# A change to a kernel

A Trainium2 kernel in raw Bass. Each change is traced through the code before it is run; then its result is given, and at the end why.

## The inputs

From the reference program:

~~~python
kernel_name = 'mk_gnn_preln_d4_gnn_r32_f25be0'
~~~

The reference program's inputs, by name, type and shape:

~~~text
x: float32 [50000, 64]
src: int32 [50000]
dst: int32 [50000]
edge_attr_64: float32 [50000, 64]
L0_gnn_W_self0: float32 [64, 64]
L0_gnn_W_neigh0: float32 [64, 64]
L0_gnn_b0: float32 [64]
L0_gnn_W_self1: float32 [64, 64]
L0_gnn_W_neigh1: float32 [64, 64]
L0_gnn_b1: float32 [64]
L1_gnn_l1_wq: float32 [64, 128]
L1_gnn_l1_bq: float32 [128]
L1_gnn_l1_wk: float32 [64, 128]
L1_gnn_l1_bk: float32 [128]
L1_gnn_l1_wv: float32 [64, 128]
L1_gnn_l1_bv: float32 [128]
L1_gnn_l1_ws: float32 [64, 64]
L1_gnn_l1_bs: float32 [64]
L1_gnn_l2_wq: float32 [64, 128]
L1_gnn_l2_bq: float32 [128]
L1_gnn_l2_wk: float32 [64, 128]
L1_gnn_l2_bk: float32 [128]
L1_gnn_l2_wv: float32 [64, 128]
L1_gnn_l2_bv: float32 [128]
L1_gnn_l2_ws: float32 [64, 64]
L1_gnn_l2_bs: float32 [64]
L2_gnn_W1: float32 [128, 64]
L2_gnn_b1: float32 [128]
L2_gnn_W2: float32 [128, 128]
L2_gnn_b2: float32 [128]
L2_gnn_W3: float32 [64, 128]
L2_gnn_b3: float32 [64]
L3_gnn_W_m1: float32 [192, 64]
L3_gnn_b_m1: float32 [64]
L3_gnn_W_m2: float32 [64, 64]
L3_gnn_b_m2: float32 [64]
L3_gnn_W_u1: float32 [64, 64]
L3_gnn_b_u1: float32 [64]
L3_gnn_W_u2: float32 [64, 64]
L3_gnn_b_u2: float32 [64]
L3_gnn_ln_gamma: float32 [64]
L3_gnn_ln_beta: float32 [64]
~~~

## The kernel

This version passes the check below. Parts that the changes do not touch are left out, as marked.

~~~python
import concourse.bass as bass
from concourse import mybir
from contextlib import ExitStack
N = 50000
E = 50000
D = 64
DH = 128
NT = 100
W = 128
T = N // NT
G = 5
GROUPS = T // G
HI, LO = 20, 25
HB = 8
CH = 125
EPAD = 391 * W + W
PADDST = 1 << 20
BIG = 1.0e30
FLOOR = -1.0e29
F32 = mybir.dt.float32
BF16 = mybir.dt.bfloat16
I32 = mybir.dt.int32
ALU = mybir.AluOpType
ACT = mybir.ActivationFunctionType
AX = mybir.AxisListType.X
LN = "red cen sq var ln rstd nrm "
CONV = ("oh he tr_h ht tr_o oht mm_g gt exp_g prod dot tr_a fwd seg sub exp tr_p wm agg den rec state_in state tr ct mm ")
PASS_STAGES = {
# ... lines 29 to 39 left out
NAMES = sorted({n for v in PASS_STAGES.values() for n in v.split()})
LOADS = {0: "x", 1: "idx hs", 2: "idx hs x", 3: "idx hs flag", 4: "idx hs flag x", 5: "idx hs", 6: "idx hs",
         7: "idx hs x", 8: "idx hs ea hr x"}
STORES = {0: "a", 1: "a", 2: "a b", 3: "a", 4: "a b", 5: "a", 6: "a", 7: "a b c", 8: "b"}
EDGE_PASSES = range(1, 9)
SKEWED = (3, 4, 8)
def rank(table, p, name):
    return sum(name in table[q].split() for q in range(p))
def start(p, name):
    return 2 + (GROUPS + 2 * (name == "oh")) * rank(PASS_STAGES, p, name)
def done(p, name, g, par):
    return g + (start(p, name) + par + 1)
def before(p, name, g, par):
    return g + (start(p, name) + par - 1)
def ended(table, p, name, per):
    return per * (GROUPS // 2) * rank(table, p + 1, name)
def loaded(p, name, g):
    return 8 * g + (8 * GROUPS * rank(LOADS, p, name) + 16)
def gathered_at(p, g):
    return 8 * G * g + (8 * G * GROUPS * (p - 1) + 32 * G)
def gathered_before(p, g):
    return 8 * G * g + (8 * G * GROUPS * (p - 1) + 16 * G)
def stored_before(p, name, g):
    return 8 * g + (8 * GROUPS * rank(STORES, p, name) + 16)
def build(nc, a, out):
    ctx = ExitStack()
    with ctx:
        ctx.enter_context(nc.allow_non_contiguous_dma(reason="short index columns and biases"))
        def sb(name, shape, dt=F32):
            return ctx.enter_context(nc.sbuf_tensor(name, shape, dt))
        def sem(name):
            return ctx.enter_context(nc.semaphore(name))
        def dram(name, shape, dt=F32):
            return nc.dram_tensor(name, shape, dt, kind="Internal").ap()
# ... lines 74 to 84 left out
        def tiles_of(table):
            return table.rearrange("(t p) f -> p t f", p=NT)
# ... lines 87 to 92 left out
        ident = sb("ident", [128, 128])
# ... lines 94 to 130 left out
        m65 = sb("m65", [128, 2, G, 65])
# ... lines 132 to 140 left out
        w0, w1, w2, w3 = (sb(f"w{k}", [NT, 2, G, D]) for k in range(4))
# ... lines 142 to 146 left out
        pr = sb("pr", [128, 2, G, 2, 65])
        al = sb("al", [128, 2, 2 * G])
        rowm = sb("rowm", [2 * G, 2, 4, W])
        flags = sb("flags", [2 * G, 2, 2, W])
# ... lines 151 to 189 left out
        P = ctx.enter_context(nc.psum_tensor("psum_all", [128, 8 * 512], F32))
        def pb(k, cols=512, off=0):
            return P[:, k * 512 + off:k * 512 + off + cols]
        def tiles(x, f):
            return x.rearrange("p (u f) -> p u f", f=f)
        IN_BANKS = ((0, 3), (3, G))
        def of_bank(k, part, rows):
            u0, u1 = IN_BANKS[part]
            return pb(k + part, (u1 - u0) * 130)[0:rows, :].rearrange("p (u h f) -> p u h f", h=2, f=65)
        def of_tile(k, u):
            return pb(k + u // 3, 130, (u % 3) * 130)
        S = {n: sem(f"st_{n}") for n in NAMES}
        L = {n: [sem(f"loaded_{n}{par}") for par in range(2)] for n in ("idx", "hs", "hr", "x", "flag", "ea")}
        ST = {n: [sem(f"stored_{n}{par}") for par in range(2)] for n in "abc"}
        gathered = [sem(f"gathered{par}") for par in range(2)]
# ... lines 205 to 229 left out
        SELF = {1: Ht[0], 2: Ht[1], 3: Ht[2], 4: Ht[3], 5: Ht[4], 6: Ht[5], 7: Ht[6], 8: Ht[7]}
        TABLE = dict(SELF)
        TABLE[8] = Ht[8]
        XIN = {0: a["x"], 2: a["x"], 4: X1, 7: X2, 8: X3}
        OUTA = {p: Ht[p] for p in range(8)}
        OUTB = {2: X1, 4: X2, 7: X3, 8: out}
        OUTC = {7: Ht[8]}
        def pass_written(eng, p):
            for n in STORES[p].split():
                for par in range(2):
                    eng.wait_ge(ST[n][par], 16 + ended(STORES, p, n, 16))
        def hold(eng):
            eng.sem_inc(held, 1)
        XSTEPS = {1: (1, 11), 2: (0, 8), 3: (7, 39), 4: (7, 39), 5: (0, 8), 6: (0, 8), 7: (0, 8), 8: (0, 18)}
        def further(eng, p, xb, xmaxc, body, prepare=None):
            first, each = XSTEPS[p]
            hold(eng)
            with eng.If(xmaxc > W):
                if prepare is not None:
                    prepare()
                    hold(eng)
                if first:
                    eng.reg_add(xb, xb, first)
                with eng.Fori(W, xmaxc, W) as j:
                    body(j)
                    hold(eng)
                    eng.reg_add(xb, xb, each)
        def skewed(eng, half, tails):
            def job(par, i):
                return par, i, i * 2
            half(job(0, 0), None, None)
            half(job(1, 0), job(0, 0), None)
            with eng.Fori(0, GROUPS // 2 - 1) as i:
                half(job(0, i + 1), job(1, i), job(0, i) if tails else None)
                half(job(1, i + 1), job(0, i + 1), job(1, i) if tails else None)
            last = GROUPS // 2 - 1
            half(None, job(1, last), job(0, last) if tails else None)
            if tails:
                half(None, None, job(1, last))
        def at(eng, xb, k):
            return eng.snap(xb, min_val=1, max_val=1 << 30) + k
# ... lines 271 to 373 left out
                def late(par, g):
                    tile0 = bass.ds(g * G + par * G, G)
                    if "hr" in names:
                        sp.wait_ge(S["pre"], before(p, "pre", g, par))
                        sp.dma_start(tiles(hsb[:, par, 0:G * D], D), tiles_of(SELF[p])[:, tile0, :]).then_inc(L["hr"][par], 16)
                    if "x" in names:
                        reader = "cen" if p == 0 else "xadd"
                        sp.wait_ge(S[reader], before(p, reader, g, par))
                        sp.dma_start(xres[:, par, :, :], tiles_of(XIN[p])[:, tile0, :]).then_inc(L["x"][par], 16)
# ... lines 383 to 436 left out
            def const(ins):
                nonlocal k
                k += 1
                ins.then_inc(pool_c, 1)
                pool.wait_ge(pool_c, k)
# ... lines 442 to 490 left out
                def gather(par, g):
                    pool.wait_ge(L["idx"][par], loaded(p, "idx", g))
                    pool.wait_ge(S[reader], before(p, reader, g, par))
                    hold(pool)
                    for u in range(G):
                        pool.indirect_dma_start(rows[:, par, u, 0:width], None, table,
                                                bass.IndirectOffsetOnAxis(ap=nidx[:, par, u:u + 1], axis=0))\
                            .then_inc(gathered[par], 16)
                def windows(par, i):
                    xmaxc = pool.value_load(maxc[0:1, bass.ds(i, 1)], min_val=0, max_val=E)
                    def body(j):
                        pool.wait_ge(baton[p], at(pool, xb, 1))
                        hold(pool)
                        for u in range(G):
                            pool.indirect_dma_start(xrows[:, u, 0:width], None, table,
                                                    bass.IndirectOffsetOnAxis(ap=xsrc[:, u:u + 1], axis=0))\
                                .then_inc(x_g, 16)
                        pool.reg_add(xg, xg, 16 * G)
                        pool.wait_ge(x_g, pool.snap(xg, min_val=1, max_val=1 << 30))
                        pool.sem_inc(baton[p], 1)
# ... lines 511 to 527 left out
        def _(pe):
# ... lines 529 to 571 left out
            def turn_onehots(q, onehot):
                for u in range(G):
                    ins = turn(pb(q + 2 + u // 4, W, (u % 4) * W)[0:NT, :], onehot[:, u, :], ident[:, :])
                return ins
            def node_to_edge(q, par):
                for u in range(G):
                    ins = mm(of_tile(q + 2, u), ohT[:, par, u * W:(u + 1) * W],
                             gS[:, par, u * 130:(u + 1) * 130], start=True, stop=True)
                return ins
            def weighted_sums(q, par, onehot):
                for u in range(G):
                    ins = mm(of_tile(q + 2, u)[0:NT, :], onehot[:, u, :], pr[:, par, u, :, :].rearrange("p h f -> p (h f)"),
                             start=True, stop=True)
                return ins
            def turn_rows(q, par, flag_rows):
                turn(pb(q, 2 * G), rowm[:, par, 1, :], ident[0:2 * G, 0:2 * G])
                return turn(pb(q, 2 * G, 16), flag_rows, ident[0:2 * G, 0:2 * G])
            def pick(q, onehot):
                for k in range(2):
                    for h in range(2):
                        for u in range(G):
                            c = h * G + u
                            ins = mm(pb(q, 1, 32 + 16 * k + c)[0:NT, :], onehot[:, u, :], xcol[:, 1 - k, c:c + 1],
                                     start=True, stop=True)
                return ins
            def turn_features(q, e):
                for u in range(G):
                    ins = turn(pb(q + 2 + u // 4, W, (u % 4) * W)[0:D, :], e[:, u, :], ident[:, :])
                return ins
            def messages(q, par, rows):
                mm(pb(q + 1, G * D), ident[:, :], rows[:, :, 0:D], start=True, stop=False)
                for u in range(G):
                    o = pb(q + 1, D, u * D)
                    mm(o, ohT[:, par, u * W:(u + 1) * W], ysb[:, par, u * D:(u + 1) * D], start=False, stop=False)
                    ins = mm(o, eT[:, par, u * W:(u + 1) * W], m1w[0:D, 2, :], start=False, stop=u == G - 1)
                return ins
            def message_sums(q, par, onehot):
                for u in range(G):
                    ins = mm(pb(q, 65, u * 65)[0:NT, :], onehot[:, u, :], sg[:, par, u, :], start=True, stop=True)
                return ins
            def conv_half(p, front, back, tail):
                l = p - 3
                end = "out" if p == 3 else "xadd"
                def need(name, job):
                    pe.wait_ge(S[name], done(p, name, job[2], job[0]))
                def freed(name, job):
                    pe.wait_ge(S[name], before(p, name, job[2], job[0]))
                f = 4 * front[0] if front else None
                if front:
                    par = front[0]
                    need("he", front)
                    pe.wait_ge(L["hs"][par], loaded(p, "hs", front[2]))
                    freed("ct", front)
                    freed(end, front)
                    hold(pe)
                    for u in range(G):
                        ins = turn(pb(f, NT, u * NT)[0:66, :], hs66[:, par, u, :], ident[0:NT, 0:NT])
                    ins.then_inc(S["tr_h"], 1)
                if back:
                    par = back[0]
                    need("dot", back)
                    turn(pb(4 * par, W)[0:2 * G, :], al[:, par, :], ident[:, :]).then_inc(S["tr_a"], 1)
                if front:
                    par = front[0]
                    need("oh", front)
                    freed("den", front)
                    freed("state_in", front)
                    turn_onehots(f, oh[:, par, :, :]).then_inc(S["tr_o"], 1)
                    need("ht", front)
                    for u in range(G):
                        ins = mm(of_tile(f, u)[0:NT, :], hT[:, par, u * NT:(u + 1) * NT],
                                 qk[:, l, :, :].rearrange("p h f -> p (h f)"), start=True, stop=True)
                    ins.then_inc(S["mm_g"], 1)
                if back:
                    par = back[0]
                    need("exp", back)
                    hold(pe)
                    turn(pb(4 * par + 1, 2 * G), rowm[:, par, 3, :], ident[0:2 * G, 0:2 * G]).then_inc(S["tr_p"], 1)
                if front:
                    need("gt", front)
                    need("oht", front)
                    node_to_edge(f, front[0]).then_inc(S["exp_g"], 1)
                if back:
                    par, i, g = back
                    q = 4 * par
                    xmaxc = pe.value_load(maxc[0:1, bass.ds(i, 1)], min_val=0, max_val=E)
                    need("wm", back)
                    weighted_sums(q, par, oh[:, par, :, :]).then_inc(S["agg"], 1)
                    if True:
                        def prepare():
                            pe.wait_ge(baton[p], at(pe, xb, 1))
                            hold(pe)
                            turn_rows(q, par, flags[:, par, 1, :]).then_inc(baton[p], 1)
                            pe.wait_ge(baton[p], at(pe, xb, 4))
                            hold(pe)
                            pick(q, oh[:, par, :, :]).then_inc(baton[p], 1)
                        def body(j):
# ... lines 669 to 672 left out
                            hold(pe)
                            node_to_edge(q, par).then_inc(baton[p], 1)
                            pe.wait_ge(baton[p], at(pe, xb, 13))
                            hold(pe)
                            turn(pb(q, W)[0:2 * G, :], al[:, par, :], ident[:, :]).then_inc(baton[p], 1)
                            pe.wait_ge(baton[p], at(pe, xb, 18))
                            hold(pe)
                            turn(pb(q + 1, 2 * G), rowm[:, par, 3, :], ident[0:2 * G, 0:2 * G])\
                                .then_inc(baton[p], 1)
                            pe.wait_ge(baton[p], at(pe, xb, 20))
                            hold(pe)
                            weighted_sums(q, par, xoh).then_inc(baton[p], 1)
                            hold(pe)
                            turn_rows(q, par, xflag[:, 1, :]).then_inc(baton[p], 1)
                            pe.wait_ge(baton[p], at(pe, xb, 24))
                            hold(pe)
                            pick(q, xoh).then_inc(baton[p], 1)
                        further(pe, p, xb, xmaxc, body, prepare)
                    need("state", back)
                    for u in range(G):
                        ins = turn(pb(q, NT, u * NT), c128[:, par, u, :], ident[0:NT, 0:NT])
                    ins.then_inc(S["tr"], 1)
                    need("ct", back)
                    for u in range(G):
                        cols = slice(u * NT, (u + 1) * NT)
                        o = pb(q + 1, D, u * D)[0:NT, :]
                        mm(o, ctb[:, par, cols], vw[:, l, :], start=True, stop=False)
                        ins = mm(o, hT[:, par, cols], sw[:, l, :], start=False, stop=True)
                    ins.then_inc(S["mm"], 1)
            def message_half(p, front, back, tail):
                def need(name, job):
                    pe.wait_ge(S[name], done(p, name, job[2], job[0]))
                def freed(name, job):
                    pe.wait_ge(S[name], before(p, name, job[2], job[0]))
                if front:
                    par = front[0]
                    f = 4 * par
                    pe.wait_ge(L["hs"][par], loaded(p, "hs", front[2]))
                    freed("pre", front)
                    for u in range(G):
# ... lines 713 to 751 left out
                if front:
                    par = front[0]
                    pe.wait_ge(L["ea"][par], 5 * loaded(p, "ea", front[2]))
                    need("oht", front)
                    hold(pe)
# ... lines 757 to 762 left out
                if front:
                    par = front[0]
                    pe.wait_ge(gathered[par], gathered_at(p, front[2]))
                    need("yt", front)
                    need("et", front)
                    messages(f, par, m65[:, par, :, :]).then_inc(S["mm_z"], 1)
                if back:
                    par = back[0]
# ... lines 771 to 775 left out
            for p in range(1, NPASS):
# ... lines 777 to 782 left out
                with pe.Fori(0, GROUPS // 2) as i:
                    g = i * 2
                    xmaxc = pe.value_load(maxc[0:1, bass.ds(i, 1)], min_val=0, max_val=E)
                    def need(name, par):
                        pe.wait_ge(S[name], done(p, name, g, par))
                    def freed(name, par):
                        pe.wait_ge(S[name], before(p, name, g, par))
# ... lines 790 to 792 left out
                        def sums_of(par, onehot, m, add):
                            q = 4 * par
                            for u in range(G):
                                c = u * width
                                ins = mm(pb(q + c // 512, width, c % 512)[0:NT, :], onehot[:, u, :], m[:, u, 0:width],
                                         start=not add, stop=not add or u == G - 1 or (c + width) % 512 == 0)
                            return ins
# ... lines 800 to 811 left out
                            def body(j):
                                pe.wait_ge(baton[p], at(pe, xb, 5))
                                hold(pe)
                                sums_of(par, xoh, xrows, False).then_inc(baton[p], 1)
# ... lines 816 to 853 left out
                    elif p == 6:
# ... lines 855 to 860 left out
                        for par in range(2):
                            need("ct", par)
                            freed("relu", par)
                            mm(pb(4 * par + 3, G * NT), g2t[:, :], ctb[:, par, :], start=True, stop=True).then_inc(S["mm"], 1)
                        for par in range(2):
                            need("relu", par)
# ... lines 867 to 887 left out
        def _(act):
# ... lines 889 to 891 left out
            for n in "abc":
                for par in range(2):
                    act.dma_start(prime_d[:, :], ident[0:16, 0:16]).then_inc(ST[n][par], 16)
                    act.wait_ge(ST[n][par], 16)
            for n in ACT_STAGES.split():
# ... lines 897 to 900 left out
            def conv_half(p, front, back, tail):
                def need(name, job):
                    act.wait_ge(S[name], done(p, name, job[2], job[0]))
                def store(name, job, buf, producer, table):
                    need(producer, job)
                    act.dma_start(tiles_of(table)[:, bass.ds(job[2] * G + job[0] * G, G), :], buf).then_inc(ST[name][job[0]], 16)
                if front:
                    par = front[0]
                    need("tr_h", front)
                    fn(hT[:, par, :], pb(4 * par, G * NT)[0:66, :], ACT.Copy).then_inc(S["ht"], 1)
                if tail:
                    par = tail[0]
                    need("cen", tail)
                    fn(w1[:, par, :, :], w0[:, par, :, :], ACT.Square).then_inc(S["sq"], 1)
                if front:
                    par = front[0]
                    need("tr_o", front)
                    fn(ohT[:, par, :], P[0:NT, (4 * par + 2) * 512:(4 * par + 2) * 512 + G * W], ACT.Copy).then_inc(S["oht"], 1)
                if back:
                    par = back[0]
                    need("sub", back)
                    fn(rowm[:, par, 3, :], rowm[:, par, 2, :], ACT.Exp).then_inc(S["exp"], 1)
                if front:
                    par = front[0]
                    need("mm_g", front)
                    fn(gS[:, par, 0:390], pb(4 * par, 390)[0:NT, :], ACT.Copy)
                    fn(gS[:, par, 390:650], pb(4 * par + 1, 260)[0:NT, :], ACT.Copy).then_inc(S["gt"], 1)
                if tail:
                    par = tail[0]
                    need("var", tail)
                    fn(small[:, par, 2, 0:G], small[:, par, 1, 0:G], ACT.Ln, bias=epsc[0:NT, 0:1], scale=1.0 / D)\
                        .then_inc(S["ln"], 1)
                    need("ln", tail)
                    fn(small[:, par, 3, 0:G], small[:, par, 2, 0:G], ACT.Exp, scale=-0.5).then_inc(S["rstd"], 1)
                if back:
                    par, i, g = back
                    xmaxc = act.value_load(maxc[0:1, bass.ds(i, 1)], min_val=0, max_val=E)
                    if True:
                        def body(j):
                            act.wait_ge(baton[p], at(act, xb, 9))
                            fn(ohT[:, par, :], P[0:NT, (4 * par + 2) * 512:(4 * par + 2) * 512 + G * W], ACT.Copy)\
                                .then_inc(baton[p], 1)
                            act.wait_ge(baton[p], at(act, xb, 17))
                            fn(rowm[:, par, 3, :], rowm[:, par, 2, :], ACT.Exp).then_inc(baton[p], 1)
                            act.wait_ge(baton[p], at(act, xb, 31))
                            fn(xs[:, 3:5, :], xs[:, 3:5, :], ACT.Exp).then_inc(baton[p], 1)
                        further(act, p, xb, xmaxc, body)
                    need("tr", back)
                    fn(ctb[:, par, :], pb(4 * par, G * NT), ACT.Copy).then_inc(S["ct"], 1)
                if tail:
                    store("a", tail, w3[:, tail[0], :, :], "nrm", OUTA[p])
                if back and p == 3:
                    need("mm", back)
                    act.wait_ge(ST["a"][par], stored_before(p, "a", g))
                    fn(w3[:, par, :, :], tiles(pb(4 * par + 1, G * D)[0:NT, :], D), ACT.Copy).then_inc(S["out"], 1)
                    store("a", back, w3[:, par, :, :], "out", OUTA[p])
                if back and p == 4:
                    store("b", back, w2[:, par, :, :], "xadd", OUTB[p])
            def message_half(p, front, back, tail):
                def need(name, job):
                    act.wait_ge(S[name], done(p, name, job[2], job[0]))
                if front:
                    par = front[0]
                    need("tr_h", front)
                    fn(hT[0:65, par, :], pb(4 * par, G * NT)[0:65, :], ACT.Copy).then_inc(S["ht"], 1)
                if tail:
                    par = tail[0]
                    need("cen", tail)
                    fn(w1[:, par, :, :], w0[:, par, :, :], ACT.Square).then_inc(S["sq"], 1)
                if back:
                    par, i, g = back
                    xmaxc = act.value_load(maxc[0:1, bass.ds(i, 1)], min_val=0, max_val=E)
                    if True:
                        def body(j):
# ... lines 975 to 982 left out
                            act.wait_ge(baton[p], at(act, xb, 11))
                            fn(z1[:, par, :], z1[:, par, :], ACT.Exp, scale=-1.0).then_inc(baton[p], 1)
                            act.wait_ge(baton[p], at(act, xb, 12))
                            fn(z2[:, par, :], z1[:, par, :], ACT.Ln, bias=epsc[:, 1:2]).then_inc(baton[p], 1)
                            act.wait_ge(baton[p], at(act, xb, 14))
                            fn(z1[:, par, :], z2[:, par, :], ACT.Exp).then_inc(baton[p], 1)
                        further(act, p, xb, xmaxc, body)
                if front:
                    par = front[0]
                    need("tr_o", front)
                    fn(ohT[:, par, :], P[0:NT, (4 * par + 2) * 512:(4 * par + 2) * 512 + G * W], ACT.Copy).then_inc(S["oht"], 1)
                if back:
                    par = back[0]
# ... lines 996 to 1001 left out
                if tail:
# ... lines 1003 to 1006 left out
                    need("ln", tail)
                    fn(small[:, par, 3, 0:G], small[:, par, 2, 0:G], ACT.Exp, scale=-0.5).then_inc(S["rstd"], 1)
                if front:
                    par = front[0]
                    need("tr_e", front)
                    fn(eT[:, par, :], P[0:D, (4 * par + 2) * 512:(4 * par + 2) * 512 + G * W], ACT.Copy).then_inc(S["et"], 1)
                if back:
# ... lines 1014 to 1016 left out
                    need("uabs", back)
                    fn(ue[:, par, :], ue[:, par, :], ACT.Exp, scale=-1.0).then_inc(S["u1"], 1)
                    need("u1", back)
                    fn(ue[:, par, :], ue[:, par, :], ACT.Ln, bias=epsc[0:D, 1:2]).then_inc(S["u2"], 1)
# ... lines 1021 to 1024 left out
                if back:
                    par = back[0]
                    need("ulsig", back)
                    fn(ue[:, par, :], ue[:, par, :], ACT.Exp).then_inc(S["u3"], 1)
                if front:
                    par = front[0]
                    need("abs", front)
                    fn(z1[:, par, :], z1[:, par, :], ACT.Exp, scale=-1.0).then_inc(S["e1"], 1)
                    need("e1", front)
                    fn(z2[:, par, :], z1[:, par, :], ACT.Ln, bias=epsc[:, 1:2]).then_inc(S["e2"], 1)
# ... lines 1035 to 1057 left out
                    def need(name, par):
                        act.wait_ge(S[name], done(p, name, g, par))
                    def freed(name, par):
                        act.wait_ge(S[name], before(p, name, g, par))
                    def store(name, par, buf, producer, table):
                        need(producer, par)
                        act.dma_start(tiles_of(table)[:, bass.ds(g * G + par * G, G), :], buf).then_inc(ST[name][par], 16)
# ... lines 1065 to 1118 left out
        def _(dve):
            v = nc.vector
            k = 0
            def step(ins):
                nonlocal k
                k += 1
                ins.then_inc(s_dve, 1)
                dve.wait_ge(s_dve, k)
            def split(x, q, r, by):
                step(v.tensor_scalar(q[:, :], x[:, :], 1.0 / by, None, ALU.mult))
                step(v.tensor_copy(dwork[:, :], q[:, :]))
                step(v.tensor_copy(q[:, :], dwork[:, :]))
                step(v.scalar_tensor_tensor(r[:, :], q[:, :], -float(by), x[:, :], ALU.mult, ALU.add))
                step(v.tensor_scalar(c1[:, :], r[:, :], 0.0, None, ALU.is_lt))
                step(v.tensor_tensor(q[:, :], q[:, :], c1[:, :], ALU.subtract))
                step(v.scalar_tensor_tensor(r[:, :], c1[:, :], float(by), r[:, :], ALU.mult, ALU.add))
                step(v.tensor_scalar(c1[:, :], r[:, :], float(by), None, ALU.is_ge))
                step(v.tensor_tensor(q[:, :], q[:, :], c1[:, :], ALU.add))
                step(v.scalar_tensor_tensor(r[:, :], c1[:, :], -float(by), r[:, :], ALU.mult, ALU.add))
# ... lines 1138 to 1158 left out
            dve.wait_ge(s_load, 16 * N_WEIGHT_LOADS)
            v.tensor_tensor(swrow[0:1, :, :], bvrow[0:1, :, 0, :], bvrow[0:1, :, 1, :], ALU.add).then_inc(s_sw, 1)
            dve.wait_ge(s_sw, 1)
            v.tensor_scalar(swrow[0:1, :, :], swrow[0:1, :, :], 0.5, None, ALU.mult).then_inc(w_dve, 1)
# ... lines 1163 to 1200 left out
            def by_node(table, tile0, f):
                return table[:, tile0].unsqueeze(2).broadcast_to([NT, G, f])
            def bias5(n):
                return bias_b[n][:, :].unsqueeze(1).broadcast_to([NT, G, D])
            def small5(par, row, f):
                return small[:, par, row, 0:G].unsqueeze(2).broadcast_to([NT, G, f])
            def heads(x, rows, f):
                return x.rearrange("p (h u) -> p u h", h=2).unsqueeze(3).broadcast_to([rows, G, 2, f])
            def both(x):
                return x.unsqueeze(2).broadcast_to([128, G, 2, 65])
            def onehots(into, rel):
                return v.tensor_tensor(into, iota_f[:, 0:NT].unsqueeze(1).broadcast_to([128, G, NT]),
                                       rel.unsqueeze(2).broadcast_to([128, G, NT]), ALU.is_equal)
            xb = dve.alloc_register("xb_dve")
            def job_helpers(p, job):
                par, i, g = job
                def baton_at(n):
                    dve.wait_ge(baton[p], at(dve, xb, n))
                def xonehots(par, n):
                    v.tensor_copy(xdf[:, :], xdst[:, :]).then_inc(baton[p], 1)
                    baton_at(n + 1)
                    v.tensor_tensor(xdf[:, :], xdf[:, :], base_f[:, bass.ds(g * G + par * G, G)], ALU.subtract)\
                        .then_inc(baton[p], 1)
                    baton_at(n + 2)
                    onehots(xoh[:, :, :], xdf[:, :]).then_inc(baton[p], 1)
                return baton_at, xonehots
            def conv_half(p, front, back, tail):
                def need(name, job):
                    dve.wait_ge(S[name], done(p, name, job[2], job[0]))
                def freed(name, job):
                    dve.wait_ge(S[name], before(p, name, job[2], job[0]))
                if front:
                    par, i, g = front
                    freed("tr_h", front)
                    v.tensor_copy(hs66[:, par, :, D + 1], hasedge[:, bass.ds(g * G + par * G, G)]).then_inc(S["he"], 1)
                if back:
                    par, i, g = back
                    q = 4 * par
                    need("tr_a", back)
                    dve.wait_ge(L["flag"][par], 2 * loaded(p, "flag", g))
                    v.tensor_tensor_scan(rowm[:, par, 0, :], flags[:, par, 0, :], pb(q, W)[0:2 * G, :], -BIG,
                                         ALU.add, ALU.max).then_inc(S["fwd"], 1)
                    need("fwd", back)
                    v.tensor_tensor_scan(rowm[:, par, 1, W - 1::-1], flags[:, par, 1, W - 1::-1],
                                         rowm[:, par, 0, W - 1::-1], -BIG, ALU.add, ALU.max).then_inc(S["seg"], 1)
                    need("seg", back)
                    v.tensor_tensor(rowm[:, par, 2, :], pb(q, W)[0:2 * G, :], rowm[:, par, 1, :],
                                    ALU.subtract).then_inc(S["sub"], 1)
                if tail:
                    par = tail[0]
                    need("xadd", tail)
                    v.reduce_sum(small[:, par, 0, 0:G], w2[:, par, :, :], AX).then_inc(S["red"], 1)
                    need("red", tail)
                    v.scalar_tensor_tensor(w0[:, par, :, :], small5(par, 0, D), -1.0 / D, w2[:, par, :, :],
                                           ALU.mult, ALU.add).then_inc(S["cen"], 1)
                if back:
                    par = back[0]
                    need("tr_p", back)
                    v.tensor_tensor(pr[:, par, :, :, :], both(m65[:, par, :, :]),
                                    heads(pb(q + 1, 2 * G), 128, 65), ALU.mult).then_inc(S["wm"], 1)
                if tail:
                    par = tail[0]
                    need("sq", tail)
                    v.reduce_sum(small[:, par, 1, 0:G], w1[:, par, :, :], AX).then_inc(S["var"], 1)
                if front:
                    par = front[0]
                    need("exp_g", front)
                    dve.wait_ge(gathered[par], gathered_at(p, front[2]))
                    for part, (u0, u1) in enumerate(IN_BANKS):
                        ins = v.tensor_tensor(pr[:, par, u0:u1, :, :], of_bank(4 * par + 2, part, 128),
                                              both(m65[:, par, :, :])[:, u0:u1], ALU.mult)
                    ins.then_inc(S["prod"], 1)
                if back:
                    par, i, g = back
                    xmaxc = dve.value_load(maxc[0:1, bass.ds(i, 1)], min_val=0, max_val=E)
                    sums = [of_bank(q + 2, part, NT) for part in range(2)]
                    den = small[:, par, 5, :]
                    den2 = den.rearrange("p (h u) -> p u h", h=2)
                    cview = c128[:, par, :, :].rearrange("p u (h f) -> p u h f", h=2)
                    baton_at, xonehots = job_helpers(p, back)
                    need("agg", back)
# ... lines 1282 to 1292 left out
                    if True:
# ... lines 1294 to 1296 left out
                        def node_maxima(into, n):
                            v.tensor_scalar(xcol[:, 0, :], pb(q, 2 * G, 16), -1.0, None, ALU.is_lt).then_inc(baton[p], 1)
                            baton_at(n + 1)
                            v.tensor_tensor(xcol[:, 1, :], pb(q, 2 * G), xcol[:, 0, :], ALU.mult).then_inc(baton[p], 1)
                            baton_at(n + 3)
                            v.tensor_scalar(xs[:, 1, :], pb(q, 2 * G, 48)[0:NT, :], -FLOOR, FLOOR, ALU.mult, ALU.add)\
                                .then_inc(baton[p], 1)
                            baton_at(n + 4)
                            v.tensor_tensor(into, xs[:, 1, :], pb(q, 2 * G, 32)[0:NT, :], ALU.add).then_inc(baton[p], 1)
                            baton_at(n + 5)
                        def prepare():
                            for part, (u0, u1) in enumerate(IN_BANKS):
                                ins = v.tensor_copy(state[:, u0:u1], sums[part])
                            ins.then_inc(baton[p], 1)
                            baton_at(2)
                            node_maxima(mx, 2)
                        def body(j):
                            baton_at(2)
                            xonehots(par, 2)
                            baton_at(5)
                            v.tensor_scalar(xrf[:, :], xrow[:, :], -BIG, None, ALU.mult).then_inc(baton[p], 1)
                            baton_at(6)
                            for s in range(2):
                                v.tensor_tensor(xflag[:, s, 1 - s:W - s], xrf[:, 1:W], xrf[:, 0:W - 1],
                                                ALU.subtract).then_inc(baton[p], 1)
                                baton_at(7 + s)
                            baton_at(11)
# ... lines 1324 to 1331 left out
                            v.tensor_tensor_scan(rowm[:, par, 0, :], xflag[:, 0, :], pb(q, W)[0:2 * G, :], -BIG,
                                                 ALU.add, ALU.max).then_inc(baton[p], 1)
                            baton_at(15)
                            v.tensor_tensor_scan(rowm[:, par, 1, W - 1::-1], xflag[:, 1, W - 1::-1],
# ... lines 1336 to 1338 left out
                            v.tensor_tensor(rowm[:, par, 2, :], pb(q, W)[0:2 * G, :], rowm[:, par, 1, :],
                                            ALU.subtract).then_inc(baton[p], 1)
                            baton_at(19)
                            v.tensor_tensor(pr[:, par, :, :, :], both(xm65[:, :, :]), heads(pb(q + 1, 2 * G), 128, 65),
# ... lines 1343 to 1347 left out
                            ins.then_inc(baton[p], 1)
                            v.tensor_tensor(xs[:, 2, :], mx, xs[:, 0, :], ALU.max).then_inc(baton[p], 1)
                            baton_at(29)
                            v.tensor_tensor(xs[:, 3, :], mx, xs[:, 2, :], ALU.subtract).then_inc(baton[p], 1)
                            v.tensor_tensor(xs[:, 4, :], xs[:, 0, :], xs[:, 2, :], ALU.subtract).then_inc(baton[p], 1)
                            baton_at(32)
                            v.tensor_copy(mx, xs[:, 2, :]).then_inc(baton[p], 1)
# ... lines 1355 to 1357 left out
                            baton_at(35)
                            v.tensor_tensor(state, state, xsum, ALU.add).then_inc(baton[p], 1)
                            baton_at(36)
                            v.tensor_scalar(den2, state[:, :, :, D], 1e-16, None, ALU.add).then_inc(baton[p], 1)
                            baton_at(37)
                            v.reciprocal(den, den).then_inc(baton[p], 1)
                            baton_at(38)
                            v.tensor_tensor(cview, state[:, :, :, 0:D], heads(den, NT, D), ALU.mult)\
                                .then_inc(baton[p], 1)
                            baton_at(39)
                        further(dve, p, xb, xmaxc, body, prepare)
                    dve.sem_inc(S["state"], 1)
                if front:
                    par = front[0]
                    need("prod", front)
                    v.reduce_sum(al[:, par, :].rearrange("p (h u) -> p u h", h=2), pr[:, par, :, :, :], AX)\
                        .then_inc(S["dot"], 1)
                if tail:
                    par, i, g = tail
                    need("rstd", tail)
                    v.tensor_tensor(small[:, par, 3, 0:G], small[:, par, 3, 0:G], dinv[:, bass.ds(g * G + par * G, G)],
                                    ALU.mult).then_inc(S["rsc"], 1)
                    need("rsc", tail)
                    dve.wait_ge(ST["a"][par], stored_before(p, "a", g))
                    v.scalar_tensor_tensor(w3[:, par, :, :], w0[:, par, :, :], 0.0, small5(par, 3, D),
                                           ALU.max, ALU.mult).then_inc(S["nrm"], 1)
                if back:
                    par, i, g = back
                    onehots(oh[:, par, :, :], drel[:, bass.ds(g * G + (2 + par) * G, G)]).then_inc(S["oh"], 1)
                    if p == 4:
                        need("mm", back)
                        dve.wait_ge(L["x"][par], loaded(p, "x", g))
                        dve.wait_ge(ST["b"][par], stored_before(p, "b", g))
                        v.tensor_tensor(w2[:, par, :, :], tiles(pb(q + 1, G * D)[0:NT, :], D),
                                        xres[:, par, :, :], ALU.add).then_inc(S["xadd"], 1)
                hold(dve)
            def message_half(p, front, back, tail):
                def need(name, job):
                    dve.wait_ge(S[name], done(p, name, job[2], job[0]))
                def freed(name, job):
                    dve.wait_ge(S[name], before(p, name, job[2], job[0]))
                if tail:
                    par = tail[0]
                    need("pre", tail)
                    v.reduce_sum(small[:, par, 0, 0:G], w2[:, par, :, :], AX).then_inc(S["red"], 1)
                    need("red", tail)
                    v.scalar_tensor_tensor(w0[:, par, :, :], small5(par, 0, D), -1.0 / D, w2[:, par, :, :],
                                           ALU.mult, ALU.add).then_inc(S["cen"], 1)
                if back:
                    par, i, g = back
# ... lines 1408 to 1415 left out
                    if True:
                        def body(j):
# ... lines 1418 to 1420 left out
                            v.scalar_tensor_tensor(z2[:, par, :], pb(q + 1, G * D), 0.0, z2[:, par, :],
                                                   ALU.min, ALU.subtract).then_inc(baton[p], 1)
                            baton_at(15)
                            v.tensor_tensor(sg[:, par, :, 0:D], tiles(pb(q + 1, G * D), D), tiles(z1[:, par, :], D),
# ... lines 1425 to 1436 left out
                if back:
                    par = back[0]
                    need("mm", back)
                    v.tensor_scalar(uz[:, par, :], pb(q + 3, G * NT)[0:D, :], u1b[:, 0:1], None, ALU.add).then_inc(S["ub"], 1)
                if tail:
                    par, i, g = tail
# ... lines 1443 to 1458 left out
                    v.tensor_tensor(w3[:, par, :, :], w0[:, par, :, :], xres[:, par, :, :], ALU.add).then_inc(S["xadd"], 1)
# ... lines 1460 to 1500 left out
                    def need(name, par):
                        dve.wait_ge(S[name], done(p, name, g, par))
                    def freed(name, par):
                        dve.wait_ge(S[name], before(p, name, g, par))
                    def tile0(par):
                        return bass.ds(g * G + par * G, G)
                    def baton_at(n):
                        dve.wait_ge(baton[p], at(dve, xb, n))
                    def xonehots(par, n):
                        v.tensor_copy(xdf[:, :], xdst[:, :]).then_inc(baton[p], 1)
                        baton_at(n + 1)
                        v.tensor_tensor(xdf[:, :], xdf[:, :], base_f[:, tile0(par)], ALU.subtract).then_inc(baton[p], 1)
                        baton_at(n + 2)
                        onehots(xoh[:, :, :], xdf[:, :]).then_inc(baton[p], 1)
                    def next_onehots():
                        for par in range(2):
                            need("agg", par)
                            onehots(oh[:, par, :, :], drel[:, bass.ds(g * G + (2 + par) * G, G)]).then_inc(S["oh"], 1)
# ... lines 1519 to 1522 left out
                            def mean(rows, signal, sem_of):
                                hold(dve)
                                signal(v.tensor_copy(deg[:, tile0(par)], rows[:, :, D]), "deg")
                                signal(v.tensor_scalar(inv, deg[:, tile0(par)], 1.0, None, ALU.max), "max")
                                hold(dve)
                                signal(v.reciprocal(inv, inv), "rec")
                                signal(v.tensor_tensor(c128[:, par, :, 0:D], rows[:, :, 0:D],
                                                       by_node(invdeg, tile0(par), D), ALU.mult), "ev")
                            def main_signal(ins, name):
                                ins.then_inc(S[name], 1)
                                need(name, par)
# ... lines 1534 to 1537 left out
                            def prepare():
                                v.tensor_copy(state, sums).then_inc(baton[p], 1)
                                baton_at(1)
                            def body(j):
                                baton_at(2)
                                xonehots(par, 2)
                                baton_at(6)
                                v.tensor_tensor(state, state, sums, ALU.add).then_inc(baton[p], 1)
                                baton_at(7)
                                steps = [7]
                                def x_signal(ins, name):
                                    steps[0] += 1
                                    ins.then_inc(baton[p], 1)
                                    baton_at(steps[0])
                                mean(state, x_signal, None)
# ... lines 1553 to 1567 left out
                            def body(j):
                                xsum = tiles(xt[:, 0:G * width], width)
                                baton_at(2)
                                xonehots(par, 2)
                                baton_at(6)
                                v.tensor_tensor(xsum, sums, by_node(scale, tile0(par), width), ALU.mult)\
                                    .then_inc(baton[p], 1)
                                baton_at(7)
                                v.tensor_tensor(into, into, xsum, ALU.add).then_inc(baton[p], 1)
                                baton_at(8)
# ... lines 1578 to 1656 left out
NPASS = 9
PE_STAGES = "tr mm mm2 agg tr_h tr_o mm_g exp_g tr_a tr_p mm_y tr_e mm_z"
ACT_STAGES = "ct out relu exp ht oht gt yt et abs uabs e1 e2 e3 u1 u2 u3 sq ln rstd"
DVE_STAGES = ("oh he ev state state_in deg max rec den xadd prod dot fwd seg sub wm pre prob rsc red cen var nrm gam bet "
              "lsig silu ub ulsig usilu")
POOL_CONSTS = 22
CNT_DONE, SCOL_DONE, FLAG_DONE, WSF_DONE = 25, 28, 32, 37
W_DVE = 11
N_WEIGHT_LOADS = 46
def kernel(**inputs):
# ... lines 1667 to 1672 left out
    for name in sorted(inputs):
        x = _np.ascontiguousarray(inputs[name])
        arrays[f"in_{name}_dram"] = x
        args[name] = nc.dram_tensor(f"in_{name}_dram", x.shape, _mybir.dt.from_np(x.dtype), kind="ExternalInput").ap()
    out = nc.dram_tensor("out_0_dram", (N, D), F32, kind="ExternalOutput").ap()
# ... lines 1678 to 1681 left out
~~~

## The check

Each version is built for the chip and then run in the instruction-level simulator with its race detector on. The run must end, and the outputs must be finite and agree with the reference within bounds. A version can fail by a data race, a semaphore race, a deadlock, NaN or inf, wrong values, a read of memory that it has not written, or a refusal by the build. The simulator fills memory that was never written with NaN and refuses most reads of bytes that still belong to an earlier tile. The race detector takes semaphore waits and drains, with what follows from them, as order. Queue order serves between TensorE's matmuls and transposes, except in the row-tile case below; on another engine it does not order a compute instruction's write after an earlier compute instruction's read, whatever the distance. It also counts as data races, when nothing orders them, two engines on one PSUM bank and 32-partition quadrant, reads included; two matmuls from different row tiles of one tiling mode into one bank and quadrant; and two Pool instructions in which different Q7 cores both read or both write the same 16 partitions, the cores being counted from each operand's start partition. A wait on an engine's compute instruction covers its earlier compute instructions. Most reads of SBUF or PSUM bytes last written under another tensor's name are refused, padding included.

## Change 1, to the kernel above

~~~diff
--- before.py
+++ after.py
@@ -627,30 +627,24 @@
                     for u in range(G):
                         ins = turn(pb(f, NT, u * NT)[0:66, :], hs66[:, par, u, :], ident[0:NT, 0:NT])
                     ins.then_inc(S["tr_h"], 1)
-                if back:
-                    par = back[0]
-                    need("dot", back)
-                    turn(pb(4 * par, W)[0:2 * G, :], al[:, par, :], ident[:, :]).then_inc(S["tr_a"], 1)
                 if front:
                     par = front[0]
                     need("oh", front)
                     freed("den", front)
                     freed("state_in", front)
                     turn_onehots(f, oh[:, par, :, :]).then_inc(S["tr_o"], 1)
+                if back:
+                    par = back[0]
+                    need("exp", back)
+                    hold(pe)
+                    turn(pb(4 * par + 1, 2 * G), rowm[:, par, 3, :], ident[0:2 * G, 0:2 * G]).then_inc(S["tr_p"], 1)
+                if front:
+                    par = front[0]
                     need("ht", front)
                     for u in range(G):
                         ins = mm(of_tile(f, u)[0:NT, :], hT[:, par, u * NT:(u + 1) * NT],
                                  qk[:, l, :, :].rearrange("p h f -> p (h f)"), start=True, stop=True)
                     ins.then_inc(S["mm_g"], 1)
-                if back:
-                    par = back[0]
-                    need("exp", back)
-                    hold(pe)
-                    turn(pb(4 * par + 1, 2 * G), rowm[:, par, 3, :], ident[0:2 * G, 0:2 * G]).then_inc(S["tr_p"], 1)
-                if front:
-                    need("gt", front)
-                    need("oht", front)
-                    node_to_edge(f, front[0]).then_inc(S["exp_g"], 1)
                 if back:
                     par, i, g = back
                     q = 4 * par
@@ -688,6 +682,11 @@
                             hold(pe)
                             pick(q, xoh).then_inc(baton[p], 1)
                         further(pe, p, xb, xmaxc, body, prepare)
+                if front:
+                    need("gt", front)
+                    need("oht", front)
+                    node_to_edge(f, front[0]).then_inc(S["exp_g"], 1)
+                if back:
                     need("state", back)
                     for u in range(G):
                         ins = turn(pb(q, NT, u * NT), c128[:, par, u, :], ident[0:NT, 0:NT])
@@ -699,6 +698,9 @@
                         mm(o, ctb[:, par, cols], vw[:, l, :], start=True, stop=False)
                         ins = mm(o, hT[:, par, cols], sw[:, l, :], start=False, stop=True)
                     ins.then_inc(S["mm"], 1)
+                if front:
+                    need("dot", front)
+                    turn(pb(f, W)[0:2 * G, :], al[:, front[0], :], ident[:, :]).then_inc(S["tr_a"], 1)
             def message_half(p, front, back, tail):
                 def need(name, job):
                     pe.wait_ge(S[name], done(p, name, job[2], job[0]))
@@ -916,10 +918,6 @@
                     par = front[0]
                     need("tr_o", front)
                     fn(ohT[:, par, :], P[0:NT, (4 * par + 2) * 512:(4 * par + 2) * 512 + G * W], ACT.Copy).then_inc(S["oht"], 1)
-                if back:
-                    par = back[0]
-                    need("sub", back)
-                    fn(rowm[:, par, 3, :], rowm[:, par, 2, :], ACT.Exp).then_inc(S["exp"], 1)
                 if front:
                     par = front[0]
                     need("mm_g", front)
@@ -947,9 +945,14 @@
                         further(act, p, xb, xmaxc, body)
                     need("tr", back)
                     fn(ctb[:, par, :], pb(4 * par, G * NT), ACT.Copy).then_inc(S["ct"], 1)
+                if front:
+                    par = front[0]
+                    need("sub", front)
+                    fn(rowm[:, par, 3, :], rowm[:, par, 2, :], ACT.Exp).then_inc(S["exp"], 1)
                 if tail:
                     store("a", tail, w3[:, tail[0], :, :], "nrm", OUTA[p])
                 if back and p == 3:
+                    par, i, g = back
                     need("mm", back)
                     act.wait_ge(ST["a"][par], stored_before(p, "a", g))
                     fn(w3[:, par, :, :], tiles(pb(4 * par + 1, G * D)[0:NT, :], D), ACT.Copy).then_inc(S["out"], 1)
@@ -1233,19 +1236,6 @@
                     par, i, g = front
                     freed("tr_h", front)
                     v.tensor_copy(hs66[:, par, :, D + 1], hasedge[:, bass.ds(g * G + par * G, G)]).then_inc(S["he"], 1)
-                if back:
-                    par, i, g = back
-                    q = 4 * par
-                    need("tr_a", back)
-                    dve.wait_ge(L["flag"][par], 2 * loaded(p, "flag", g))
-                    v.tensor_tensor_scan(rowm[:, par, 0, :], flags[:, par, 0, :], pb(q, W)[0:2 * G, :], -BIG,
-                                         ALU.add, ALU.max).then_inc(S["fwd"], 1)
-                    need("fwd", back)
-                    v.tensor_tensor_scan(rowm[:, par, 1, W - 1::-1], flags[:, par, 1, W - 1::-1],
-                                         rowm[:, par, 0, W - 1::-1], -BIG, ALU.add, ALU.max).then_inc(S["seg"], 1)
-                    need("seg", back)
-                    v.tensor_tensor(rowm[:, par, 2, :], pb(q, W)[0:2 * G, :], rowm[:, par, 1, :],
-                                    ALU.subtract).then_inc(S["sub"], 1)
                 if tail:
                     par = tail[0]
                     need("xadd", tail)
@@ -1255,6 +1245,7 @@
                                            ALU.mult, ALU.add).then_inc(S["cen"], 1)
                 if back:
                     par = back[0]
+                    q = 4 * par
                     need("tr_p", back)
                     v.tensor_tensor(pr[:, par, :, :, :], both(m65[:, par, :, :]),
                                     heads(pb(q + 1, 2 * G), 128, 65), ALU.mult).then_inc(S["wm"], 1)
@@ -1262,14 +1253,6 @@
                     par = tail[0]
                     need("sq", tail)
                     v.reduce_sum(small[:, par, 1, 0:G], w1[:, par, :, :], AX).then_inc(S["var"], 1)
-                if front:
-                    par = front[0]
-                    need("exp_g", front)
-                    dve.wait_ge(gathered[par], gathered_at(p, front[2]))
-                    for part, (u0, u1) in enumerate(IN_BANKS):
-                        ins = v.tensor_tensor(pr[:, par, u0:u1, :, :], of_bank(4 * par + 2, part, 128),
-                                              both(m65[:, par, :, :])[:, u0:u1], ALU.mult)
-                    ins.then_inc(S["prod"], 1)
                 if back:
                     par, i, g = back
                     xmaxc = dve.value_load(maxc[0:1, bass.ds(i, 1)], min_val=0, max_val=E)
@@ -1369,9 +1352,30 @@
                     dve.sem_inc(S["state"], 1)
                 if front:
                     par = front[0]
+                    need("exp_g", front)
+                    dve.wait_ge(gathered[par], gathered_at(p, front[2]))
+                    for part, (u0, u1) in enumerate(IN_BANKS):
+                        ins = v.tensor_tensor(pr[:, par, u0:u1, :, :], of_bank(4 * par + 2, part, 128),
+                                              both(m65[:, par, :, :])[:, u0:u1], ALU.mult)
+                    ins.then_inc(S["prod"], 1)
+                if front:
+                    par = front[0]
                     need("prod", front)
                     v.reduce_sum(al[:, par, :].rearrange("p (h u) -> p u h", h=2), pr[:, par, :, :, :], AX)\
                         .then_inc(S["dot"], 1)
+                if front:
+                    par, i, g = front
+                    f = 4 * par
+                    need("tr_a", front)
+                    dve.wait_ge(L["flag"][par], 2 * loaded(p, "flag", g))
+                    v.tensor_tensor_scan(rowm[:, par, 0, :], flags[:, par, 0, :], pb(f, W)[0:2 * G, :], -BIG,
+                                         ALU.add, ALU.max).then_inc(S["fwd"], 1)
+                    need("fwd", front)
+                    v.tensor_tensor_scan(rowm[:, par, 1, W - 1::-1], flags[:, par, 1, W - 1::-1],
+                                         rowm[:, par, 0, W - 1::-1], -BIG, ALU.add, ALU.max).then_inc(S["seg"], 1)
+                    need("seg", front)
+                    v.tensor_tensor(rowm[:, par, 2, :], pb(f, W)[0:2 * G, :], rowm[:, par, 1, :],
+                                    ALU.subtract).then_inc(S["sub"], 1)
                 if tail:
                     par, i, g = tail
                     need("rstd", tail)
~~~

### Trace

1. The hunks, in order.
- PE `conv_half`, first hunk: the `tr_a` turn of `al` for `back` goes; the `tr_p` turn (bank q+1) now stands before `mm_g`; `exp_g` leaves its place.
- PE, second and third hunks: `exp_g` for `front` (banks f+2, f+3) stands after `further`; `tr_a` for `front` (bank f, from `al[:, front[0], :]`) stands last.
- ACT, first hunk: `exp` (rowm row 2 to row 3) for `back` goes.
- ACT, second hunk: `exp` for `front` comes after `ct`, with `par = front[0]`; the p == 3 block gains `par, i, g = back`.
- DVE hunks: `fwd`, `seg`, `sub` for `back` go; `q = 4 * par` moves to the `wm` block; `prod` moves after `state`; `fwd`, `seg`, `sub` for `front` follow `dot`, on rowm, flags and bank f.

2. Job parities. `skewed` calls half(job(0,0), None), half(job(1,0), job(0,0)), then half(job(0,1), job(1,0), tail job(0,0)) and half(job(1,1), job(0,1), tail job(1,0)), and so on. So front and back always have opposite parity, and tail has front's parity. The last calls are half(None, job(1,49), job(0,49)) and half(None, None, job(1,49)); T = 500 and GROUPS = 100, so i ends at 49.

3. Can the new order deadlock? In a middle half PE runs tr_h, tr_o, tr_p(back), mm_g, agg, windows, exp_g(front), tr, mm, tr_a(front). ACT runs ht, sq, oht, gt, ln, rstd, windows, ct, exp(front). DVE runs he, red, cen, wm, var, the back normalisation, windows, `state`, prod, dot, fwd, seg, sub, rsc, nrm, oh, xadd.
- `need("gt", front)` on PE: ACT's gt waits mm_g, which is earlier on PE.
- `need("state", back)` on PE: DVE reaches it before its wait for `exp_g`.
- `need("sub", front)` on ACT: DVE waits for tr_a, which PE issues after mm; mm needs ct, and ACT issues ct before this wait. `need("dot", front)` is met once exp_g and the gather are done.
- `need("exp", back)` on PE: exp for that job was issued at the end of the previous half. In the first half back is None and job(0,0) gets tr_a, fwd, seg, sub and exp as front. The counts for each stage still rise once per job, in job order.
No cycle appears among the printed lines.

4. Does the flag load arrive early enough? DVE now waits `2 * loaded(p, "flag", g)` in the job's own half, one half earlier. The SP lines for the flag load lie in the left-out `early`, so their exact waits are not visible. The printed `late` waits only for xadd of the same-parity predecessor, and that job finished its back part one half earlier. The forecast does not lean on this load.

5. Is bank f free for `turn(pb(f, W)...)`? Its earlier content is mm_g, which ACT copies out in gt; PE executed `need("gt", front)` before exp_g. DVE reads the new content in fwd and sub. In the next half exp waited sub, PE waited exp for tr_p, and only afterwards can windows or `tr` overwrite bank q. TensorE writes follow issue order, and the two parities use disjoint banks 0-3 and 4-7. Closed by `need("exp", back)`.

6. Are pr, al and rowm protected? prod writes `pr[:, par]` of front after the previous same-parity agg, for which DVE ran `need("agg", back)`. wm overwrites pr after `need("tr_p", back)`, which follows exp, sub, tr_a and dot, so the reduce's read is over. rowm row 2 is rewritten by sub after wm's tr_p wait, which covers ACT's earlier exp read. Row 3 is rewritten by exp after sub, which follows that same tr_p wait on DVE. These close. Windows use back's copies, while front's are the other parity.

7. Next come the names carried by Python variables. On PE, the moved block uses `front[0]` and `f` and does not assign `par`, so the following `tr`, `ct`, `mm` lines still have back's `par` and `q`. On DVE, `q` is set in the wm block from back; the final back block does `par, i, g = back` again. Both are correct.

8. On ACT the last assignments in a full half are `par, i, g = back` before the windows, then the new `par = front[0]` with the exp. The p == 3 block reassigns by `par, i, g = back`. The next block is:
`if back and p == 4: store("b", back, w2[:, par, :, :], "xadd", OUTB[p])`.
The p == 3 block is not taken in pass 4, and `if tail: store("a", tail, w3[:, tail[0], ...])` assigns nothing. Which `par` does the store see? The second half of pass 4 has front = job(1,0), back = job(0,0), hence par = 1. Before the change it was 0.

9. Effect in that half. `store` waits `need("xadd", back)`, for job(0,0). It then issues a DMA reading `w2[:, 1]` into X2's tiles 0 to 4 and increments `ST["b"][job[0]]`, that is ST["b"][0]. DVE has just put the result into `w2[:, 0]`. So X2 receives the other parity's old bytes.

10. Is this DMA read ordered with the next write of `w2[:, 1]`? In the third half back is job(1,0), and DVE runs `need("mm", back)`, `L["x"][1]`, and `dve.wait_ge(ST["b"][1], stored_before(p, "b", g))`, then `v.tensor_tensor(w2[:, par, :, :], ...)` with par = 1. The DMA in flight signals ST["b"][0]. ST["b"][1] is already high enough from the priming store and the earlier pass's stores, as stored_before at g = 0 asks only for what precedes this pass. ACT does not wait for the DMA either: the Trainium skill's DMA page makes the full completion semaphore the evidence that a DMA has finished, and issuing it proves nothing. The mm and L["x"] waits follow from PE and SP work that does not include ST["b"][0]. Nothing orders the read before the write.

11. Middle trip: half(job(0,i+1), job(1,i)) stores `w2[:, 0]` on ST["b"][1], while DVE's next xadd, for job(0,i+1), writes `w2[:, 0]` after waiting ST["b"][0]. The same crossed pair arises in every full half. Only half(None, job(1,49), ...) has par equal to back's, since front is None. Red and cen of a tail use the tail's own `w2`, so they neither repair nor order this.

12. Weighing. Certain faults: a store whose source parity is crossed, giving an unordered DMA read and DVE write of `w2` from the start of pass 4, and wrong rows in X2 that pass 7 later adds. The race is met during the run, long before outputs are compared. The source region was probably written in the earlier passes, so an unwritten read is unlikely. The forecast is a data race on `w2`, with wrong values behind it.

Verdict before the run: it fails with a data race (chance of passing: 3 in 100).

### Result

The version failed with a data race.

~~~text
RaceCondition: Single-core race (core 0)
WRITE(w2) without proper synchronization with prior op READ(w2) that updates stored_b0 to 832, but this WRITE only waited on stored_b0 >= 816. The prior op is SDMA packets on HWDGE queue of Activation (qActDynamicHW) engines 0,1,2,3,4,5,6,7,8,9 (#506 on engine 0).
Prior Instruction I-9858 : ACT DMACopy wait:S[st_xadd]>=103 out=[dt.float32@x2_set:[[64, 100], [6400, 5], [1, 64]]] in=[dt.float32@w2_set+320:[[640, 100], [64, 5], [1, 64]]] queue=qActDynamicHW mode=Copy oob_is_err=True cce_op=AluOpType.bypass single_packet=False ant_dge_precooked=True  update:S[stored_b0]+=16
Current Instruction I-13088 : DVE TensorTensor wait:S[stored_b1]>=R[DVE_tmp_13085] out=[dt.float32@w2_set+320:[[640, 100], [1, 320]]] in=[dt.float32@psum_all_set+2560:[[4096, 100], [1, 320]], dt.float32@xres_set+320:[[640, 100], [1, 320]]] op=AluOpType.add  update:S[st_xadd]++1
~~~

## Trying a fix

Steps 8 to 10 found it: Activation's I-9858 reads `w2_set+320`, parity 1, yet raises `stored_b0` to 832; DVE's I-13088 overwrites those bytes after waiting `stored_b1`. The moved `par = front[0]` set it off. The store's source has to take its parity from `back`.

~~~diff
--- before.py
+++ after.py
@@ -959,5 +959,5 @@
                     store("a", back, w3[:, par, :, :], "out", OUTA[p])
                 if back and p == 4:
-                    store("b", back, w2[:, par, :, :], "xadd", OUTB[p])
+                    store("b", back, w2[:, back[0], :, :], "xadd", OUTB[p])
             def message_half(p, front, back, tail):
                 def need(name, job):
~~~

With `back[0]`, the store reads the half that its `xadd` wait covers, and the next write of that half waits for the same `ST["b"]` semaphore. No count or order changes. Pass 3, which shares the moved stages, apparently ran through. What remains is a fault only pass 4 could show, in its tails, or wrong values at the end; the left-out flag load is a small uncertainty. Chance of passing: 91 in 100.

The patched version passed the check.

The pass confirms that the crossed buffer parity was the fault; the patched version was not run on a chip. The patch cures it: the store again reads the bytes that its own wait and semaphore cover. It gives up nothing of the change, keeping the moved stages and adding no wait. The printed lines show no second place with the slip. The forecast's remark on the left-out flag load was an open doubt, not a cause.

## Why change 1 failed

The deciding rule is in the message: the write must be ordered after the read's completion, for instance by a wait on the semaphore which that completion updates or by something ordered after such a wait. The Trainium skill's DMA page likewise gives the full completion increment as the ordering that a kernel author has. Before the change, `par, i, g = back` stood last before this store, so buffer and semaphore agreed.

A chip would be harmed too (not run): the code sends the other parity's rows to X2 whatever the timing.

The trace in hindsight. The trace's forecast was right, by the real cause. Step 8 decided it, finding that `par` had been reassigned from `front`; steps 9 and 10 gave the pair that the message names.
Step 5 is false in "In the next half exp waited sub": after the change exp takes `front` and waits for sub at the end of the same half, as step 3 says; only PE's wait for exp, before tr_p, is in the next half. Its closure still holds.
Step 4 left the flag load open because its lines are left out. The pass of the patched version settles that doubt and the deadlock question of step 3 for the simulator. The wrong values forecast behind the race were not run to a comparison, but follow from the code; the patched version does not have them.

To carry over. When a software-pipelining change moves a block that assigns a shared Python name such as `par`, follow that name to each later use in the same function, and check that a store's buffer, tiles and semaphore all come from one job.
